# A change to a kernel

A Trainium2 kernel in raw Bass. Each change is traced through the code before it is run; then its result is given, and at the end why.

## The inputs

From the reference program:

~~~python
kernel_name = 'mk_perceiver_d1_seqx_r2_05b1f0'
~~~

The reference program's inputs, by name, type and shape:

~~~text
x: float32 [32, 32, 512]
ctx_1024: float32 [32, 257, 512]
mask_1x1xSxS2_ik0: int32 [1, 1, 32, 257]
L0_xattn_W_q: float32 [512, 512]
L0_xattn_b_q: float32 [512]
L0_xattn_W_k: float32 [512, 512]
L0_xattn_b_k: float32 [512]
L0_xattn_W_v: float32 [512, 512]
L0_xattn_b_v: float32 [512]
L0_xattn_W_o: float32 [512, 512]
L0_xattn_b_o: float32 [512]
L0_attn_Wq: float32 [512, 512]
L0_attn_Wk: float32 [512, 512]
L0_attn_Wv: float32 [512, 512]
L0_attn_Wg: float32 [512, 512]
L0_attn_bg: float32 [512]
L0_attn_Wo: float32 [512, 512]
L0_attn_bo: float32 [512]
L0_attn_ln_gamma: float32 [512]
L0_attn_ln_beta: float32 [512]
L0_ffn_W1: float32 [2048, 512]
L0_ffn_b1: float32 [2048]
L0_ffn_W2: float32 [512, 2048]
L0_ffn_b2: float32 [512]
~~~

## The kernel

This version passes the check below. Parts that the changes do not touch are left out, as marked.

~~~python
from contextlib import ExitStack
import numpy as np
import concourse.bass as bass
from concourse import mybir
ALU = mybir.AluOpType
ACT = mybir.ActivationFunctionType
AX_X = mybir.AxisListType.X
F32 = mybir.dt.float32
F32R = mybir.dt.float32r
BF16 = mybir.dt.bfloat16
I32 = mybir.dt.int32
RADD = bass.bass_isa.ReduceOp.add
P = 128
B, S, D = 32, 32, 512
KEYS = 257
KPAD = KEYS + 1
H, DH = 16, 32
C = D // P
HG = P // DH
T = B * S // P
SPT = P // S
FF = 2048
FC = FF // P
# ... lines 24 to 29 left out
BASE = 16512
def build_block(nc, x, ctx_t, last_t, mask, head_mask, ident, decay,
                w_xq, w_xk, w_xv, w_xo, w_q, w_k, w_v, w_g, w_o, w_1, w_2,
                b_xq, b_xk, b_xv, b_xo, b_g, b_o, gamma, beta, b_1, b_2, last_values, out):
    with ExitStack() as stack:
        def sb(name, shape, dt, offset):
            return nc.alloc_sbuf_tensor_at(name, [P] + shape, dt, offset=BASE + offset)
        def pair(name, shape, offset):
            size = 4 * int(np.prod(shape))
            return [sb(f"{name}_{p}", shape, F32R, offset + size * i) for i, p in enumerate(("high", "low"))]
        def sem(name):
            return stack.enter_context(nc.semaphore(name))
        K = 1024
        X = sb("X", [T, D], F32, 0)
        w1q = sb("w1q", [C, FF], BF16, 16 * K)
        w2q = sb("w2q", [FC, D], BF16, 32 * K)
        idf = sb("idf", [P], F32, 48 * K)
        idb = sb("idb", [P], BF16, 48 * K + 512)
        small_at = 48 * K + 768
        def vec(name, shape):
            nonlocal small_at
            t = sb(name, shape, F32, small_at)
# ... lines 52 to 62 left out
        hmask = vec("hmask", [HG])
        w_sums, w_pairs = vec("w_sums", [2, C]), vec("w_pairs", [2, 2])
# ... lines 65 to 67 left out
        lastT = vec("lastT", [C, B])
        U = 51 * K
        assert small_at <= U
        R = U + 80 * K
        END = 229344 - BASE
        wk, wv = pair("wk", [C, D], U), pair("wv", [C, D], U + 16 * K)
        qT = pair("qT", [C, B * S], U + 32 * K)
        OT = sb("OT", [C, B * S], F32, U + 64 * K)
        row_xo = sb("row_xo", [D], F32, U + 64 * K)
        xT, wxq = pair("xT", [C, B * S], R), pair("wxq", [C, D], R + 32 * K)
        stage = [sb(f"stage{i}", [C, D], F32, R + 48 * K + 8 * K * i) for i in range(2)]
        xn = sb("xn", [2, D], F32, R + 64 * K)
        vlast = sb("vlast", [D], F32, R + 68 * K)
        ctxs = [pair("ctx0", [C, KPAD], R), pair("ctx1", [C, KPAD], R + 8256)]
        kT = pair("kT", [C, KPAD], R + 16512)
        at = R + 24768
# ... lines 84 to 90 stand in the diff
        probs = sb("probs", [C, KEYS], F32, at)
# ... lines 92 to 99 stand in the diff
        dec = sb("dec", [HG, C, P], F32, R + 32 * K)
        row_b1 = sb("row_b1", [FF], F32, R + 40 * K)
        row_gamma, row_beta, row_bg, row_bo, row_b2 = (
            sb(f"row_{n}", [D], F32, R + 64 * K + 2 * K * m) for m, n in enumerate(("gamma", "beta", "bg", "bo", "b2")))
        tn, rT_sb = sb("tn", [D], F32, R), sb("rT_sb", [C, P], F32, R)
        tT = pair("tT", [C, P], R + 2 * K)
        q_sb, k_sb = sb("q_sb", [D], F32, R + 6 * K), sb("k_sb", [D], F32, R + 8 * K)
        tqT, tkT = sb("tqT", [C, P], F32, R + 10 * K), sb("tkT", [C, P], F32, R + 12 * K)
        gT = pair("gT", [C, P], R + 10 * K)
        v_sb, z_sb, th_sb = (sb(n, [D], F32, R + (14 + 2 * m) * K) for m, n in enumerate(("v_sb", "z_sb", "th_sb")))
        s_sb = sb("s_sb", [HG, C, P], F32, R + 20 * K)
        r_sb, y_sb = sb("r_sb", [D], F32, R + 28 * K), sb("y_sb", [D], F32, R + 30 * K)
        h_sb, hq = sb("h_sb", [FF], F32, R + 48 * K), sb("hq", [FF], BF16, R + 56 * K)
        hqT = sb("hqT", [FC, P], BF16, R + 60 * K)
        yq, yqT = sb("yq", [D], BF16, R + 74 * K), sb("yqT", [C, P], BF16, R + 75 * K)
        assert R + 76 * K <= END
        bank = [stack.enter_context(nc.psum_tensor(f"bank{i}", [P, 512], F32)) for i in range(8)]
        bank_b = {i: bank[i][:, :].bitcast(BF16) for i in (0, 5, 6)}
        x_landed, small_landed = sem("x_landed"), sem("small_landed")
        stage_landed = [sem("stage0_landed"), sem("stage1_landed")]
        weights_high, weights_low = sem("weights_high"), sem("weights_low")
        inputs_set, exponents_set, residual_biased = sem("inputs_set"), sem("exponents_set"), sem("residual_biased")
        x_stats, x_moments, x_veps, x_rstd = sem("x_stats"), sem("x_moments"), sem("x_veps"), sem("x_rstd")
        x_scaled, x_turned, xT_high, xT_low = sem("x_scaled"), sem("x_turned"), sem("xT_high"), sem("xT_low")
        last_projected, last_kept, last_stored = sem("last_projected"), sem("last_kept"), sem("last_stored")
        q_projected, q_high, q_low = sem("q_projected"), sem("q_high"), sem("q_low")
        context_landed, context_high, context_split = sem("context_landed"), sem("context_high"), sem("context_split")
        last_landed, heads_spread = [sem("last0_landed"), sem("last1_landed")], sem("heads_spread")
        keys_projected, keys_high, keys_low = sem("keys_projected"), sem("keys_high"), sem("keys_low")
        values_projected, values_kept = sem("values_projected"), sem("values_kept")
# ... lines 130 to 136 stand in the diff
        rows_landed = sem("rows_landed")
        t_stats, t_moments, t_veps, t_rstd = sem("t_stats"), sem("t_moments"), sem("t_veps"), sem("t_rstd")
        t_scaled, t_turned, tT_high, tT_low = sem("t_scaled"), sem("t_turned"), sem("tT_high"), sem("tT_low")
        t_projected, qkv_kept = sem("t_projected"), sem("qkv_kept")
        gates_biased, tanh_ready, gates_ready = sem("gates_biased"), sem("tanh_ready"), sem("gates_ready")
        qk_turned, tqT_kept, tkT_kept = sem("qk_turned"), sem("tqT_kept"), sem("tkT_kept")
        s_ready, s_decayed, retained = sem("s_ready"), sem("s_decayed"), sem("retained")
        rT_kept, r_turned = sem("rT_kept"), sem("r_turned")
        r_stats, r_moments, r_veps, r_rstd = sem("r_stats"), sem("r_moments"), sem("r_veps"), sem("r_rstd")
        r_scaled, r_shifted, r_gated = sem("r_scaled"), sem("r_shifted"), sem("r_gated")
        g_turned, gT_high, gT_low = sem("g_turned"), sem("gT_high"), sem("gT_low")
        r_projected, r_added, t_rebiased = sem("r_projected"), sem("r_added"), sem("t_rebiased")
        y_stats, y_moments, y_veps, y_rstd = sem("y_stats"), sem("y_moments"), sem("y_veps"), sem("y_rstd")
        y_scaled, y_step, y_rounded, y_ready = sem("y_scaled"), sem("y_step"), sem("y_rounded"), sem("y_ready")
        y_turned, yT_kept = sem("y_turned"), sem("yT_kept")
        hidden, h_biased, h_active = sem("hidden"), sem("h_biased"), sem("h_active")
        h_step, h_rounded, h_ready = sem("h_step"), sem("h_rounded"), sem("h_ready")
        h_turned, hT_kept = sem("h_turned"), sem("hT_kept")
        ffn_projected, ffn_biased, out_ready, stored = (
            sem("ffn_projected"), sem("ffn_biased"), sem("out_ready"), sem("stored"))
        block = stack.enter_context(nc.Block())
        def later(n):
            return not isinstance(n, int) or n >= 1
        def hold(dve, place, signal, value):
            dve.wait_ge(signal, value)
            dve.memset(carrier[:, place:place + 1], 0.0)
        def chunked(w):
            return w.rearrange("(c p) n -> p c n", p=P)
        def product(pe, to, left, right):
            for c in range(C):
                for i, j in ((0, 0), (0, 1), (1, 0)):
                    last = pe.matmul(to, left(i, c), right(j, c), start=(c == 0 and i + j == 0),
                                     stop=(c == C - 1 and i == 1))
            return last
        staged_weights = [(w_xq, wxq), (w_xk, wk), (w_xv, wv), (w_xo, wxo)] + [
            (w, wt[n]) for w, n in ((w_q, "q"), (w_k, "k"), (w_v, "v"), (w_g, "g"), (w_o, "o"))]
        small = [(idf[:, :], ident), (bxq[:, :], b_xq), (bxk[:, :], b_xk), (bxv[:, :], b_xv),
                 (hmask[:, :], head_mask), (lastT[:, :, :], last_t.rearrange("c p b -> p c b")),
                 (row_xo[:, :], b_xo.unsqueeze(0).broadcast_to([P, D]))]
        small += [(mask_i[S * j:S * (j + 1), :], mask) for j in range(HG)]
        tail_rows = [(dec[:, :, :, :], decay), (row_b1[:, :], b_1.unsqueeze(0).broadcast_to([P, FF]))]
        tail_rows += [(r[:, :], v.unsqueeze(0).broadcast_to([P, D])) for r, v in (
            (row_gamma, gamma), (row_beta, beta), (row_bg, b_g), (row_bo, b_o), (row_b2, b_2))]
# ... lines 180 to 182 left out
        S_BANK = (5, 6, 3, 1)
        UP_BANK = (5, 6, 3, 4)
        @block.sync
        def _(sp):
            def load_weight(n):
                if n >= 2:
                    sp.wait_ge(weights_low, n - 1)
                    if n == 4:
                        sp.wait_ge(last_projected, 1)
                sp.dma_start(stage[n % 2][:, :, :], chunked(staged_weights[n][0])).then_inc(stage_landed[n % 2], 16)
            sp.dma_start(X[:, :, :], x.rearrange("(t p) d -> p t d", p=P)).then_inc(x_landed, 16)
            load_weight(0)
            load_weight(1)
            load_weight(2)
# ... lines 197 to 220 stand in the diff
                load_weight(n)
            with sp.Fori(0, T) as t:
                sp.wait_ge(out_ready, t + 1)
                sp.dma_start(out[bass.ds(t * P, P), :], X[:, bass.ds(t, 1), :].rearrange("p t d -> p (t d)")).then_inc(stored, 16)
            sp.wait_ge(stored, 16 * T)
        @block.tensor
        def _(pe):
            pe.wait_ge(small_landed, 16 * len(small))
            for t in range(T):
# ... lines 230 to 232 left out
                for c in range(C):
                    last = pe.transpose(bank[t % 2][:, c * P:(c + 1) * P], xn[:, t % 2, c * P:(c + 1) * P], idf[:, :])
                last.then_inc(x_turned, 1)
            staged_ready(pe, 2)
            for c in range(C):
                last = pe.matmul(bank[2][0:B, :], lastT[:, c, :], stage[0][:, c, :], start=(c == 0), stop=(c == C - 1))
            last.then_inc(last_projected, 1)
            pe.wait_ge(weights_low, 1)
            pe.wait_ge(xT_low, T)
            for n in range(2 * C):
                half, g = n // C, n % C
                if n >= C:
                    pe.wait_ge(q_low, n - C + 1)
                product(pe, bank[4 + n % 4][:, :], lambda i, c: wxq[i][:, c, g * P:(g + 1) * P],
                        lambda j, c: xT[j][:, c, half * 512:(half + 1) * 512]).then_inc(q_projected, 1)
            pe.wait_ge(weights_low, 3)
            def project_keys(b, par):
                pe.wait_ge(context_split, b + 1)
                for m in range(C):
                    if m == 0 and later(b):
                        pe.wait_ge(keys_low, 4 * b)
                    if m in (1, 2) and later(b):
# ... lines 255 to 257 left out
                    product(pe, bank[m % 3][:, 0:KPAD], lambda i, c: wk[i][:, c, m * P:(m + 1) * P],
                            lambda j, c: ctxs[par][j][:, c, :]).then_inc(keys_projected, 1)
            def project_values(b, par, half):
                pe.wait_ge(keys_low, 4 * b + 2 + half)
                product(pe, bank[1 + half][:, :], lambda i, c: ctxs[par][i][:, c, half * P:(half + 1) * P],
                        lambda j, c: wv[j][:, c, :]).then_inc(values_projected, 1)
            def score(b, par):
# ... lines 265 to 271 stand in the diff
                                         kT[j][:, g, :], start=(i + j == 0), stop=(i == 1))
                    last.then_inc(scores_ready, 1)
            def turn(b):
                pe.wait_ge(probs_ready, 4 * b + 4)
                for half in range(2):
                    for g in range(C):
# ... lines 278 to 314 stand in the diff
                if t >= 2:
                    pe.wait_ge(o_added, t - 1)
                product(pe, bank[t % 2][:, :], lambda i, c: oT[i][:, c, t * P:(t + 1) * P],
                        lambda j, c: wxo[j][:, c, :]).then_inc(o_projected, 1)
            pe.wait_ge(o_added, T)
            pe.wait_ge(weights_low, len(staged_weights))
            def turn_tokens(t):
                pe.wait_ge(t_scaled, t + 1)
                if later(t):
                    pe.wait_ge(gates_biased, t)
                for c in range(C):
                    last = pe.transpose(bank[2][:, c * P:(c + 1) * P], tn[:, c * P:(c + 1) * P], idf[:, :])
                last.then_inc(t_turned, 1)
            def project_tokens(t, n, ffn=True):
# ... lines 329 to 332 left out
                if n == 1 and later(t):
# ... lines 334 to 336 left out
                if n == 3 and later(t):
# ... lines 338 to 340 left out
            def turn_queries_keys(t):
                for n, source in enumerate((q_sb, k_sb)):
                    pe.wait_ge(qkv_kept, 3 * t + 1 + n)
                    for c in range(C):
                        last = pe.transpose(bank[n][:, c * P:(c + 1) * P], source[:, c * P:(c + 1) * P], idf[:, :])
                    last.then_inc(qk_turned, 1)
            def retention_scores(t):
                pe.wait_ge(tqT_kept, t + 1)
                pe.wait_ge(tkT_kept, t + 1)
                for j in range(HG):
                    if j == 2:
                        pe.wait_ge(qkv_kept, 3 * t + 3)
                    rows = slice(DH * j, DH * (j + 1))
                    for g in range(C):
                        last = pe.matmul(bank[S_BANK[j]][:, g * P:(g + 1) * P], tkT[rows, g, :], tqT[rows, g, :],
                                         start=True, stop=True)
                    last.then_inc(s_ready, 1)
            def retain(t, ffn=True):
                if ffn:
                    pe.wait_ge(ffn_biased, t - 1)
                for j in range(HG):
                    pe.wait_ge(s_decayed, 4 * t + j + 1)
                    for g in range(C):
                        h = HG * g + j
                        last = pe.matmul(bank[7][DH * j:DH * (j + 1), g * P:(g + 1) * P],
                                         v_sb[:, h * DH:(h + 1) * DH], s_sb[:, j, g, :], start=True, stop=True)
                last.then_inc(retained, 1)
            def turn_retained(t):
                pe.wait_ge(rT_kept, t + 1)
                for c in range(C):
                    last = pe.transpose(bank[7][:, c * P:(c + 1) * P], rT_sb[:, c, :], idf[:, :])
                last.then_inc(r_turned, 1)
            def turn_gated(t):
                pe.wait_ge(r_gated, t + 1)
                for c in range(C):
                    last = pe.transpose(bank[2][:, c * P:(c + 1) * P], r_sb[:, c * P:(c + 1) * P], idf[:, :])
                last.then_inc(g_turned, 1)
# ... lines 378 to 383 left out
            def turn_quantised(t):
                pe.wait_ge(y_ready, t + 1)
                for c in range(C):
                    last = pe.transpose(bank_b[0][:, c * P:(c + 1) * P], yq[:, c * P:(c + 1) * P], idb[:, :])
                last.then_inc(y_turned, 1)
            def feed_up(t, quarters):
                pe.wait_ge(yT_kept, t + 1)
                for n in quarters:
                    for c in range(C):
                        last = pe.matmul(bank[UP_BANK[n]][:, :], yqT[:, c, :], w1q[:, c, n * 512:(n + 1) * 512],
                                         start=(c == 0), stop=(c == C - 1))
                    last.then_inc(hidden, 1)
            def turn_hidden(t):
                for half in range(2):
                    pe.wait_ge(h_ready, 2 * t + 1 + half)
                    for c in range(FC // 2):
                        f = half * FC // 2 + c
                        last = pe.transpose(bank_b[5 + half][:, c * P:(c + 1) * P], hq[:, f * P:(f + 1) * P], idb[:, :])
                    last.then_inc(h_turned, 1)
            def feed_down(t):
                for f in range(FC):
                    if f % (FC // 2) == 0:
                        pe.wait_ge(hT_kept, 2 * t + 1 + f // (FC // 2))
                    last = pe.matmul(bank[7][:, :], hqT[:, f, :], w2q[:, f, :], start=(f == 0), stop=(f == FC - 1))
                last.then_inc(ffn_projected, 1)
            def tail(t, front=True, back=True, down=True, more=True):
# ... lines 410 to 428 left out
                if more:
# ... lines 430 to 443 left out
            with pe.Fori(2, T - 1) as t:
                tail(t)
            tail(T - 1, more=False)
            tail(T, front=False, more=False)
            tail(T + 1, front=False, back=False, more=False)
        @block.scalar
        def _(act):
            for dst, src in small:
                act.dma_start(dst, src).then_inc(small_landed, 16)
            def split_weight(n):
                staged_ready(act, n)
                act.activation(staged_weights[n][1][0][:, :, :], stage[n % 2][:, :, :], ACT.Copy).then_inc(weights_high, 1)
            split_weight(0)
            split_weight(1)
            act.wait_ge(small_landed, 16 * len(small))
            for t in range(T):
                act.wait_ge(x_turned, t + 1)
                act.activation(xT[0][:, :, t * P:(t + 1) * P], bank[t % 2][:, :].rearrange("p (c n) -> p c n", c=C),
# ... lines 462 to 468 stand in the diff
                act.activation(qT[0][:, g, half * 512:(half + 1) * 512], bank[4 + n % 4][:, :], ACT.Identity,
                               bias=bxq[:, g:g + 1]).then_inc(q_high, 1)
            def keep_keys(b, m):
                act.wait_ge(keys_projected, 4 * b + m + 1)
                act.activation(kT[0][:, m, :], bank[m % 3][:, 0:KPAD], ACT.Identity,
                               bias=bxk[:, m:m + 1]).then_inc(keys_high, 1)
            def exponentiate(b, g):
                act.wait_ge(scores_masked, 4 * b + g + 1)
                act.activation(probs[:, g, :], probs[:, g, :], ACT.Exp, bias=nmax[:, g:g + 1], scale=-1.0,
                               accum_out=rowsum[:, g:g + 1]).then_inc(exps_ready, 1)
            def keep_values(b, par, half):
# ... lines 480 to 489 stand in the diff
                    exponentiate(b - 1, 1)
                keep_keys(b, 0)
                if later(b):
                    exponentiate(b - 1, 2)
# ... lines 494 to 525 stand in the diff
                if n == 7:
                    act.wait_ge(o_projected, T)
                if n == 8:
                    act.wait_ge(o_low, C)
                split_weight(n)
            def tokens_high(t):
                act.wait_ge(t_turned, t + 1)
                act.activation(tT[0][:, :, :], bank[2][:, :].rearrange("p (c n) -> p c n", c=C), ACT.Copy).then_inc(tT_high, 1)
            def keep_projected(t, n):
                act.wait_ge(t_projected, 4 * t + n + 1)
                act.activation((q_sb, k_sb, v_sb)[n][:, :], bank[QKVG_BANK[n]][:, :], ACT.Copy).then_inc(qkv_kept, 1)
            def keep_queries_keys(t):
                for n, (to, kept) in enumerate(((tqT, tqT_kept), (tkT, tkT_kept))):
                    act.wait_ge(qk_turned, 2 * t + n + 1)
                    act.activation(to[:, :, :], bank[n][:, :].rearrange("p (c n) -> p c n", c=C), ACT.Copy).then_inc(kept, 1)
# ... lines 541 to 545 left out
            def tail(t, front=True, back=True, down=True, more=True):
# ... lines 547 to 551 left out
                if back:
                    act.wait_ge(g_turned, t)
                    act.activation(gT[0][:, :, :], bank[2][:, :].rearrange("p (c n) -> p c n", c=C), ACT.Copy,
# ... lines 555 to 557 left out
                if down:
                    for half in range(2):
                        act.wait_ge(h_turned, 2 * (t - 2) + half + 1)
                        act.activation(hqT[:, half * FC // 2:(half + 1) * FC // 2, :],
                                       bank_b[5 + half][:, :].rearrange("p (c n) -> p c n", n=P), ACT.Copy).then_inc(hT_kept, 1)
# ... lines 563 to 566 left out
                if more:
                    tokens_high(t + 1)
                if back:
                    act.wait_ge(y_turned, t)
                    act.activation(yqT[:, :, :], bank_b[0][:, 0:D].rearrange("p (c n) -> p c n", c=C), ACT.Copy).then_inc(yT_kept, 1)
                if front:
                    act.wait_ge(retained, t + 1)
                    act.activation(rT_sb[:, :, :], bank[7][:, :].rearrange("p (g n) -> p g n", g=C), ACT.Copy).then_inc(rT_kept, 1)
# ... lines 575 to 583 left out
        def _(pool):
# ... lines 585 to 589 left out
            def invert_deviation(norm, eps, n, n_moments, moments, veps, rstd, t):
                _, mom, ve, rs = norm
                pool.wait_ge(moments, n_moments)
                pool.tensor_tensor(ve[:, 0:n], mom[:, 0:n, 1], eps[:, 0:n], ALU.add).then_inc(veps, 1)
# ... lines 594 to 598 left out
            pool.tensor_tensor(X[:, :, :], X[:, :, :], row_xo[:, :].unsqueeze(1).broadcast_to([P, T, D]),
                               ALU.add).then_inc(residual_biased, 1)
            pool.wait_ge(q_low, 2 * C)
            def spread_heads(b, par):
                if later(b - 1):
                    pool.wait_ge(scores_ready, 4 * (b - 1))
                for i in range(2):
                    source = qT[i][:, :, bass.ds(b * S, S)].bitcast(F32).unsqueeze(2).broadcast_to([P, C, HG, S])
                    pool.tensor_tensor(qbd[par][i][:, :, :, :], source,
                                       hmask[:, :].unsqueeze(1).unsqueeze(3).broadcast_to([P, C, HG, S]),
                                       ALU.mult).then_inc(heads_spread, 1)
# ... lines 610 to 613 left out
            def load_chunk(n):
                to = stage[n % 2][:, :, :] if chunks[n].ndim == 3 else flat[n % 2]
                pool.dma_start(to, chunks[n]).then_inc(ffn_landed[n % 2], 16)
            def chunk_ready(n):
                pool.wait_ge(ffn_landed[n % 2], 16 * (n // 2 + 1))
            def pass_chunk(n):
                pool.wait_ge(ffn_summed, n + 1)
# ... lines 621 to 631 left out
            def quantise_chunk(n):
                m = n - 8
                chunk_ready(n)
                at = flat[n % 2]
                to = w1q[:, m, :] if m < C else w2q[:, 4 * (m - C):4 * (m - C + 1), :].rearrange("p f d -> p (f d)")
                pool.tensor_scalar(at, at, w_inv[:, m // C:m // C + 1], ROUND, ALU.mult, ALU.add).then_inc(ffn_step, 1)
                pool.wait_ge(ffn_step, 3 * m + 1)
                pool.tensor_scalar(at, at, ROUND, 1.0, ALU.subtract, ALU.min).then_inc(ffn_step, 1)
                pool.wait_ge(ffn_step, 3 * m + 2)
                last = pool.tensor_scalar(to, at, -1.0, None, ALU.max).then_inc(ffn_step, 1)
# ... lines 642 to 665 left out
            def add_bias(t):
                pool.wait_ge(t_scaled, t + 1)
                at = X[:, bass.ds(t, 1), :].rearrange("p t d -> p (t d)")
                pool.tensor_tensor(at, at, row_bo[:, :], ALU.add).then_inc(t_rebiased, 1)
# ... lines 670 to 686 left out
        def _(dve):
# ... lines 688 to 692 left out
            dve.memset(raw[:, :, KEYS:KPAD], 0.0).then_inc(inputs_set, 1)
            dve.wait_ge(small_landed, 16 * len(small))
            dve.tensor_scalar(mbias_early[:, :], mask_i[:, :], 0, MASKED, ALU.is_equal, ALU.mult).then_inc(inputs_set, 1)
            dve.tensor_copy(idb[:, :], idf[:, :]).then_inc(inputs_set, 1)
# ... lines 697 to 705 left out
            def turned_low(t):
                dve.wait_ge(xT_high, t + 1)
                part = (slice(None), slice(None), slice(t * P, (t + 1) * P))
                dve.tensor_tensor(xT[1][part], bank[t % 2][:, :].rearrange("p (c n) -> p c n", c=C),
                                  xT[0][part].bitcast(F32), ALU.subtract).then_inc(xT_low, 1)
            for t in range(T):
                if t >= 2:
                    dve.wait_ge(x_turned, t - 1)
                dve.tensor_scalar(xn[:, t % 2, :], X[:, t, :], x_norm[1][:, t, 0:1], x_norm[3][:, t:t + 1],
                                  ALU.subtract, ALU.mult).then_inc(x_scaled, 1)
# ... lines 716 to 720 left out
            for n in range(2 * C):
                half, g = n // C, n % C
                dve.wait_ge(q_high, n + 1)
                part = (slice(None), g, slice(half * 512, (half + 1) * 512))
                dve.scalar_tensor_tensor(out=qT[1][part], in0=bank[4 + n % 4][:, :], scalar=bxq[:, g:g + 1],
                                         in1=qT[0][part].bitcast(F32), op0=ALU.add, op1=ALU.subtract).then_inc(q_low, 1)
# ... lines 727 to 729 left out
            def split_context(b, par):
                dve.wait_ge(context_landed, 16 * b + 16)
                if later(b - 1):
                    dve.wait_ge(values_projected, 2 * (b - 1))
                high, low = ctxs[par]
                dve.tensor_copy(high[:, :, :], raw[:, :, :]).then_inc(context_high, 1)
                dve.wait_ge(context_high, b + 1)
# ... lines 737 to 742 stand in the diff
                                         accum_out=nmax[:, g:g + 1]).then_inc(scores_masked, 1)
            def keep_keys_low(b, m):
                dve.wait_ge(keys_high, 4 * b + m + 1)
                dve.scalar_tensor_tensor(out=kT[1][:, m, :], in0=bank[m % 3][:, 0:KPAD], scalar=bxk[:, m:m + 1],
                                         in1=kT[0][:, m, :].bitcast(F32), op0=ALU.add, op1=ALU.subtract).then_inc(keys_low, 1)
            def invert_sums(b, pair_):
                dve.wait_ge(exps_ready, 4 * b + 2 * pair_ + 2)
                part = slice(2 * pair_, 2 * pair_ + 2)
                dve.reciprocal(rrow[:, part], rowsum[:, part]).then_inc(sums_inverted, 1)
# ... lines 752 to 764 stand in the diff
                normalise(b, 1)
# ... lines 766 to 772 stand in the diff
                keep_keys_low(b, 0)
                keep_keys_low(b, 1)
                if later(b):
                    invert_sums(b - 1, 0)
                    normalise(b - 1, 0)
                    normalise(b - 1, 1)
                keep_keys_low(b, 2)
                if later(b):
                    invert_sums(b - 1, 1)
                    normalise(b - 1, 2)
                    normalise(b - 1, 3)
                keep_keys_low(b, 3)
# ... lines 785 to 801 stand in the diff
                dve.scalar_tensor_tensor(out=oT[1][:, g, :], in0=OT[:, g, :], scalar=bxv[:, g:g + 1],
                                         in1=oT[0][:, g, :].bitcast(F32), op0=ALU.add, op1=ALU.subtract).then_inc(o_low, 1)
            split_weight(4)
            for t in range(T):
                dve.wait_ge(o_projected, t + 1)
                dve.tensor_tensor(X[:, t, :], X[:, t, :], bank[t % 2][:, :], ALU.add).then_inc(o_added, 1)
                if t in (2, 4):
# ... lines 809 to 813 left out
            def tile(t):
                return X[:, bass.ds(t, 1), :].rearrange("p t d -> p (t d)")
            def moments_of(source, norm, stats, moments, n, place):
                dve.bn_stats(norm[0][:, 0, :], source).then_inc(stats, 1)
                hold(dve, place, stats, n)
                dve.bn_aggr(norm[1][:, 0, :], norm[0][:, 0, :]).then_inc(moments, 1)
            def normalise_tokens(t):
                moments_of(tile(t), t_norm, t_stats, t_moments, t + 1, 4)
                dve.wait_ge(t_rstd, t + 1)
                dve.tensor_scalar(tn[:, :], tile(t), t_norm[1][:, 0, 0:1], t_norm[3][:, 0:1],
                                  ALU.subtract, ALU.mult).then_inc(t_scaled, 1)
# ... lines 825 to 828 left out
            def quantiser(scales, step, n, weight):
                dve.wait_ge(step, 4 * n + 1)
                dve.tensor_scalar(scales[:, 1:2], scales[:, 0:1], QUANT_EPS, 1.0 / QB, ALU.max, ALU.mult).then_inc(step, 1)
                dve.wait_ge(step, 4 * n + 2)
                dve.reciprocal(scales[:, 2:3], scales[:, 1:2]).then_inc(step, 1)
                dve.tensor_scalar(scales[:, 3:4], scales[:, 1:2], w_scale[:, weight:weight + 1], None, ALU.mult).then_inc(step, 1)
                dve.wait_ge(step, 4 * n + 4)
            def quantise_tokens(t, between=None):
# ... lines 837 to 840 left out
                dve.tensor_scalar(y_sb[:, :], tile(t), y_norm[1][:, 0, 0:1], y_norm[3][:, 0:1],
                                  ALU.subtract, ALU.mult).then_inc(y_scaled, 1)
# ... lines 843 to 845 left out
                dve.tensor_scalar(y_sb[:, :], y_sb[:, :], y_quant[:, 2:3], ROUND, ALU.mult, ALU.add).then_inc(y_rounded, 1)
                dve.wait_ge(y_rounded, t + 1)
                dve.tensor_scalar(yq[:, :], y_sb[:, :], ROUND, QB, ALU.subtract, ALU.min).then_inc(y_ready, 1)
            def bias_hidden(t, n):
                part = slice(n * 512, (n + 1) * 512)
                dve.wait_ge(hidden, 4 * t + n + 1)
                dve.scalar_tensor_tensor(out=h_sb[:, part], in0=bank[UP_BANK[n]][:, :], scalar=y_quant[:, 3:4],
                                         in1=row_b1[:, part], op0=ALU.mult, op1=ALU.add).then_inc(h_biased, 1)
            def gate(t):
                dve.wait_ge(t_projected, 4 * t + 4)
                dve.tensor_tensor(z_sb[:, :], bank[QKVG_BANK[3]][:, :], row_bg[:, :], ALU.add).then_inc(gates_biased, 1)
            def finish_gate(t):
                dve.wait_ge(tanh_ready, t + 1)
                dve.scalar_tensor_tensor(out=z_sb[:, :], in0=th_sb[:, :], scalar=1.0, in1=z_sb[:, :],
                                         op0=ALU.add, op1=ALU.mult).then_inc(gates_ready, 1)
            def decay_scores(t):
                for j in range(HG):
                    dve.wait_ge(s_ready, 4 * t + j + 1)
                    dve.tensor_tensor(s_sb[:, j, :, :], bank[S_BANK[j]][:, :].rearrange("p (c n) -> p c n", c=C),
                                      dec[:, j, :, :], ALU.mult).then_inc(s_decayed, 1)
# ... lines 866 to 869 left out
            def quantise_hidden(t, half):
                part = slice(half * FF // 2, (half + 1) * FF // 2)
                dve.tensor_scalar(h_sb[:, part], h_sb[:, part], h_quant[:, 2:3], ROUND, ALU.mult, ALU.add).then_inc(h_rounded, 1)
                dve.wait_ge(h_rounded, 2 * t + half + 1)
                dve.tensor_scalar(hq[:, part], h_sb[:, part], ROUND, QB, ALU.subtract, ALU.min).then_inc(h_ready, 1)
            def scale_retained(t):
# ... lines 876 to 878 left out
                dve.scalar_tensor_tensor(out=r_sb[:, :], in0=bank[7][:, :], scalar=r_norm[1][:, 0, 0:1],
                                         in1=row_gamma[:, :], op0=ALU.subtract, op1=ALU.mult).then_inc(r_scaled, 1)
            def gate_retained(t):
                dve.wait_ge(r_rstd, t + 1)
                dve.wait_ge(r_scaled, t + 1)
                dve.scalar_tensor_tensor(out=r_sb[:, :], in0=r_sb[:, :], scalar=r_norm[3][:, 0:1],
                                         in1=row_beta[:, :], op0=ALU.mult, op1=ALU.add).then_inc(r_shifted, 1)
                dve.wait_ge(r_shifted, t + 1)
                dve.wait_ge(gates_ready, t + 1)
                dve.tensor_tensor(r_sb[:, :], r_sb[:, :], z_sb[:, :], ALU.mult).then_inc(r_gated, 1)
            def add_forward(t):
                part = h_sb[:, 0:D]
                dve.wait_ge(ffn_projected, t + 1)
                dve.scalar_tensor_tensor(out=part, in0=bank[7][:, :], scalar=h_quant[:, 3:4],
                                         in1=row_b2[:, :], op0=ALU.mult, op1=ALU.add).then_inc(ffn_biased, 1)
                dve.wait_ge(ffn_biased, t + 1)
                dve.tensor_tensor(tile(t), tile(t), part, ALU.add).then_inc(out_ready, 1)
# ... lines 896 to 901 left out
            def add_retained(t):
                dve.wait_ge(r_projected, t + 1)
                dve.wait_ge(t_rebiased, t + 1)
                dve.tensor_tensor(tile(t), tile(t), bank[4][:, :], ALU.add).then_inc(r_added, 1)
                hold(dve, 7, r_added, t + 1)
            def tail(t, front=True, back=True, down=True, more=True):
# ... lines 908 to 922 left out
                if more:
# ... lines 924 to 934 left out
                if more:
# ... lines 936 to 940 left out
            with dve.Fori(2, T - 1) as t:
                tail(t)
            tail(T - 1, more=False)
            tail(T, front=False, more=False)
            tail(T + 1, front=False, back=False, more=False)
def shape_constants():
    ident = np.eye(P, dtype=np.float32)
    head_mask = np.repeat(np.eye(HG, dtype=np.float32), DH, axis=0)
    gammas = 1.0 - 2.0 ** (-5.0 - np.arange(H, dtype=np.float64))
    s, t = np.meshgrid(np.arange(P), np.arange(P), indexing="ij")
    seen = (s // S == t // S) & (t >= s)
    decay = np.where(seen[None], gammas[:, None, None] ** np.maximum(t - s, 0)[None], 0.0) / np.sqrt(float(DH))
    decay = decay.reshape(C, HG, P, P).transpose(2, 1, 0, 3)
    return ident, head_mask, np.ascontiguousarray(decay.astype(np.float32))
def layout(inputs):
# ... lines 956 to 970 stand in the diff
    return {n: np.ascontiguousarray(a) for n, a in arrays.items()}
def kernel(**inputs):
    import concourse.bacc as bacc
    from concourse.bass_utils import run_bass_kernel_spmd
    arrays = layout(inputs)
# ... lines 976 to 982 stand in the diff
    return r.results[0]["out"].reshape(B, S, D)
~~~

## The check

Each version is built for the chip and then run in the instruction-level simulator with its race detector on. The run must end, and the outputs must be finite and agree with the reference within bounds. A version can fail by a data race, a semaphore race, a deadlock, NaN or inf, wrong values, a read of memory that it has not written, or a refusal by the build. The simulator fills memory that was never written with NaN and refuses most reads of bytes that still belong to an earlier tile.

## Change 1, to the kernel above

~~~diff
--- before.py
+++ after.py
@@ -84,7 +84,8 @@
         vals = sb("vals", [2, 2, D], F32, at)
         qbd = [pair("qbd0", [C, HG, S], at + 8 * K), pair("qbd1", [C, HG, S], at + 12 * K)]
         pT = sb("pT", [2, C, P], F32, at + 16 * K)
-        pT_last = sb("pT_last", [C, P], F32, at + 20 * K)
+        last_part, o_sb = sb("last_part", [C, DH], F32, at + 20 * K), sb("o_sb", [C, DH], F32, at + 20 * K + 512)
+        v_last = [sb(f"v_last{i}", [C, DH], F32, at + 21 * K + 512 * i) for i in range(2)]
         mbias = sb("mbias", [KEYS], F32, at + 22 * K)
         assert at + 22 * K + 4 * KEYS <= R + 48 * K
         at = R + 64 * K
@@ -92,8 +93,7 @@
         mask_i = sb("mask_i", [KEYS], I32, at + 6208 + 4128)
         mbias_early = sb("mbias_early", [KEYS], F32, at + 6208 + 4128 + 1056)
         raw = sb("raw", [C, KPAD], F32, at + 6208)
-        v_last = [sb("v_last0", [D], F32, at + 4160), sb("v_last1", [D], F32, at + 6208 + 4128)]
-        assert at + 6208 + 4128 + 2 * K <= END
+        assert at + 6208 + 4128 + 1056 + 4 * KEYS <= END
         wxo = pair("wxo", [C, D], U + 48 * K)
         oT = pair("oT", [C, B * S], R)
         wt = {n: pair("w" + n, [C, D], U + 16 * K * m) for m, n in enumerate("qkvgo")}
@@ -130,7 +130,8 @@
         scores_ready, scores_masked, exps_ready = sem("scores_ready"), sem("scores_masked"), sem("exps_ready")
         sums_inverted, probs_ready = sem("sums_inverted"), sem("probs_ready")
         probs_turned, probs_kept = sem("probs_turned"), sem("probs_kept")
-        mixed, mixed_kept = sem("mixed"), sem("mixed_kept")
+        last_weighed, mixed, mixed_kept = sem("last_weighed"), sem("mixed"), sem("mixed_kept")
+        mixed_turned, OT_kept = sem("mixed_turned"), sem("OT_kept")
         ffn_landed = [sem("ffn0_landed"), sem("ffn1_landed")]
         ffn_summed, ffn_step, ffn_scaled = sem("ffn_summed"), sem("ffn_step"), sem("ffn_scaled")
         o_high, o_low, o_projected, o_added = sem("o_high"), sem("o_low"), sem("o_projected"), sem("o_added")
@@ -197,24 +198,28 @@
             sp.wait_ge(inputs_set, 2)
             sp.dma_start(raw[:, :, 0:KEYS], ctx_t[:, :, 0, :].rearrange("c p k -> p c k")).then_inc(context_landed, 16)
             sp.wait_ge(last_kept, 1)
-            sp.dma_start(last_values, vlast[0:B, :]).then_inc(last_stored, 16)
+            sp.dma_start(last_values, vlast[0:B, :].rearrange("b (j w) -> b j w", j=HG)).then_inc(last_stored, 16)
             sp.wait_ge(last_stored, 16)
-            sp.dma_start(v_last[0][0:1, :], last_values[0:1, :]).then_inc(last_landed[0], 16)
+            def load_last(b, par):
+                sp.dma_start(v_last[par][:, :, :],
+                             last_values[bass.ds(b, 1), :, :].rearrange("b j w -> (b j) w").unsqueeze(1).broadcast_to(
+                                 [HG, S, C * DH])).then_inc(last_landed[par], 16)
+            load_last(0, 0)
             def load(b, par):
                 sp.wait_ge(context_split, b)
                 sp.dma_start(raw[:, :, 0:KEYS],
                              ctx_t[:, :, bass.ds(b, 1), :].rearrange("c p b k -> p c (b k)")).then_inc(context_landed, 16)
                 if later(b - 1):
-                    sp.wait_ge(mixed, b - 1)
-                sp.dma_start(v_last[par][0:1, :], last_values[bass.ds(b, 1), :]).then_inc(last_landed[par], 16)
+                    sp.wait_ge(last_weighed, b - 1)
+                load_last(b, par)
             load(1, 1)
-            with sp.Fori(0, B // 2 - 1) as i:
-                load(2 * i + 2, 0)
-                load(2 * i + 3, 1)
+            with sp.Fori(1, B // 2) as i:
+                load(2 * i, 0)
+                load(2 * i + 1, 1)
             sp.wait_ge(ffn_step, 24)
             for n in range(3, 5):
                 load_weight(n)
-            sp.wait_ge(mixed, B)
+            sp.wait_ge(OT_kept, B)
             for dst, src in tail_rows:
                 sp.dma_start(dst, src).then_inc(rows_landed, 16)
             for n in range(5, len(staged_weights)):
@@ -265,7 +270,7 @@
                 pe.wait_ge(heads_spread, 2 * b + 2)
                 pe.wait_ge(keys_low, 4 * b + 4)
                 if later(b):
-                    pe.wait_ge(probs_kept, 3 * b)
+                    pe.wait_ge(probs_kept, 2 * b)
                 for g in range(C):
                     for i, j in ((0, 0), (0, 1), (1, 0)):
                         last = pe.matmul(bank[4 + g][:, 0:KPAD], qbd[par][i][:, g, :, :].rearrange("p j q -> p (j q)"),
@@ -278,37 +283,44 @@
                         last = pe.transpose(bank[4 + half][:, g * P:(g + 1) * P],
                                             probs[:, g, half * P:(half + 1) * P], idf[:, :])
                     last.then_inc(probs_turned, 1)
-                for g in range(C):
-                    last = pe.transpose(bank[6][0:1, g * P:(g + 1) * P], probs[:, g, KEYS - 1:KEYS], idf[:, :])
-                last.then_inc(probs_turned, 1)
-            def mix(b, par, nth):
-                pe.wait_ge(probs_kept, 3 * b + 3)
+            def mix(b, par):
+                pe.wait_ge(probs_kept, 2 * b + 2)
                 pe.wait_ge(values_kept, 2 * b + 2)
-                pe.wait_ge(last_landed[par], 16 * nth + 16)
                 if later(b):
                     pe.wait_ge(mixed_kept, b)
                 for g in range(C):
-                    to, own = bank[3][:, g * P:(g + 1) * P], slice(g * P, (g + 1) * P)
                     for half in range(2):
-                        pe.matmul(to, vals[:, par, half, own], pT[:, half, g, :], start=(half == 0), stop=False)
-                    last = pe.matmul(to, v_last[par][0:1, own], pT_last[0:1, g, :], start=False, stop=True)
+                        for j in range(HG):
+                            h = HG * g + j
+                            last = pe.matmul(bank[3][DH * j:DH * (j + 1), g * DH:(g + 1) * DH],
+                                             pT[:, half, g, j * S:(j + 1) * S], vals[:, par, half, h * DH:(h + 1) * DH],
+                                             start=(half == 0), stop=(half == 1))
                 last.then_inc(mixed, 1)
-            def sequence(b, par, nth):
+            def turn_mixed(b):
+                pe.wait_ge(mixed_kept, b + 1)
+                if b > 0 if isinstance(b, int) else False:
+                    pe.wait_ge(OT_kept, b)
+                pe.transpose(bank[3][:, P:2 * P], o_sb[:, :, :].rearrange("p g w -> p (g w)"), idf[:, :]).then_inc(mixed_turned, 1)
+            def sequence(b, par):
                 project_keys(b, par)
+                if later(b - 1):
+                    turn_mixed(b - 2)
                 project_values(b, par, 0)
                 if later(b):
                     turn(b - 1)
                 project_values(b, par, 1)
                 if later(b):
-                    mix(b - 1, 1 - par, nth)
+                    mix(b - 1, 1 - par)
                 score(b, par)
-            sequence(0, 0, 0)
-            with pe.Fori(0, B // 2 - 1) as i:
-                sequence(2 * i + 1, 1, i)
-                sequence(2 * i + 2, 0, i)
-            sequence(B - 1, 1, B // 2 - 1)
+            sequence(0, 0)
+            sequence(1, 1)
+            with pe.Fori(1, B // 2) as i:
+                sequence(2 * i, 0)
+                sequence(2 * i + 1, 1)
+            turn_mixed(B - 2)
             turn(B - 1)
-            mix(B - 1, 1, B // 2 - 1)
+            mix(B - 1, 1)
+            turn_mixed(B - 1)
             pe.wait_ge(weights_low, 4)
             pe.wait_ge(o_low, C)
             for t in range(T):
@@ -462,7 +474,8 @@
                                ACT.Copy).then_inc(xT_high, 1)
             split_weight(2)
             act.wait_ge(last_projected, 1)
-            act.activation(vlast[0:B, :], bank[2][0:B, :], ACT.Copy).then_inc(last_kept, 1)
+            act.activation(vlast[0:B, :].rearrange("b (j g w) -> b g j w", j=HG, g=C),
+                           bank[2][0:B, :].rearrange("b (g j w) -> b g j w", g=C, j=HG), ACT.Copy).then_inc(last_kept, 1)
             for n in range(2 * C):
                 half, g = n // C, n % C
                 act.wait_ge(q_projected, n + 1)
@@ -480,10 +493,13 @@
                 act.wait_ge(values_projected, 2 * b + half + 1)
                 act.activation(vals[:, par, half, :], bank[1 + half][:, :], ACT.Copy).then_inc(values_kept, 1)
             def keep_turned(b):
-                for n, to in enumerate((pT[:, 0, :, :], pT[:, 1, :, :], pT_last[0:1, :, :])):
-                    act.wait_ge(probs_turned, 3 * b + n + 1)
-                    rows = 1 if n == 2 else P
-                    act.activation(to, bank[4 + n][0:rows, :].rearrange("p (g n) -> p g n", g=C), ACT.Copy).then_inc(probs_kept, 1)
+                for half in range(2):
+                    act.wait_ge(probs_turned, 2 * b + half + 1)
+                    act.activation(pT[:, half, :, :], bank[4 + half][:, :].rearrange("p (g n) -> p g n", g=C), ACT.Copy).then_inc(probs_kept, 1)
+            def keep_output(b):
+                act.wait_ge(mixed_turned, b + 1)
+                act.activation(OT[:, :, bass.ds(b * S, S)], bank[3][:, P:2 * P].rearrange("p (j q) -> p j q", j=HG),
+                               ACT.Copy).then_inc(OT_kept, 1)
             def sequence(b, par):
                 if later(b):
                     exponentiate(b - 1, 0)
@@ -494,32 +510,36 @@
                     exponentiate(b - 1, 3)
                 for m in range(1, C):
                     keep_keys(b, m)
+                if later(b - 1):
+                    keep_output(b - 2)
                 keep_values(b, par, 0)
                 if later(b):
                     keep_turned(b - 1)
                 keep_values(b, par, 1)
-            def sum_magnitudes(i, k):
-                act.wait_ge(ffn_landed[k], 16 * i + 16)
+            def sum_magnitudes(n, k):
+                act.wait_ge(ffn_landed[k], 8 * (n - k) + 16)
                 flat = stage[k][:, :, :].rearrange("p c n -> p (c n)")
                 act.activation(flat, flat, ACT.Abs,
-                               accum_out=w_sums[:, :, :].rearrange("p m c -> p (m c)")[:, bass.ds(2 * i + k, 1)]).then_inc(ffn_summed, 1)
+                               accum_out=w_sums[:, :, :].rearrange("p m c -> p (m c)")[:, bass.ds(n, 1)]).then_inc(ffn_summed, 1)
             sequence(0, 0)
-            with act.Fori(0, C) as i:
-                sum_magnitudes(i, 0)
+            sequence(1, 1)
+            with act.Fori(1, C + 1) as i:
+                sum_magnitudes(2 * i - 2, 0)
+                sequence(2 * i, 0)
+                sum_magnitudes(2 * i - 1, 1)
                 sequence(2 * i + 1, 1)
-                sum_magnitudes(i, 1)
-                sequence(2 * i + 2, 0)
-            with act.Fori(C, B // 2 - 1) as i:
+            with act.Fori(C + 1, B // 2) as i:
+                sequence(2 * i, 0)
                 sequence(2 * i + 1, 1)
-                sequence(2 * i + 2, 0)
-            sequence(B - 1, 1)
+            keep_output(B - 2)
             for g in range(C):
                 exponentiate(B - 1, g)
             act.wait_ge(q_low, 2 * C)
             act.wait_ge(heads_spread, 2 * B)
             split_weight(3)
             keep_turned(B - 1)
-            act.wait_ge(mixed_kept, B)
+            keep_output(B - 1)
+            act.wait_ge(OT_kept, B)
             for g in range(C):
                 act.activation(oT[0][:, g, :], OT[:, g, :], ACT.Identity, bias=bxv[:, g:g + 1]).then_inc(o_high, 1)
             for n in range(4, len(staged_weights)):
@@ -737,6 +757,8 @@
                 dve.tensor_tensor(low[:, :, :], raw[:, :, :], high[:, :, :].bitcast(F32),
                                   ALU.subtract).then_inc(context_split, 1)
             def mask_scores(b, g):
+                if g == 0 and later(b):
+                    hold(dve, 5, last_weighed, b)
                 hold(dve, g, scores_ready, 4 * b + g + 1)
                 dve.tensor_tensor_reduce(out=probs[:, g, :], in0=bank[4 + g][:, 0:KEYS], in1=mbias[:, :], scale=-SCALE,
                                          scalar=BIG, op0=ALU.add, op1=ALU.min,
@@ -752,13 +774,18 @@
             def normalise(b, g):
                 dve.wait_ge(sums_inverted, 2 * b + g // 2 + 1)
                 dve.tensor_scalar(probs[:, g, :], probs[:, g, :], rrow[:, g:g + 1], None, ALU.mult).then_inc(probs_ready, 1)
+            def weigh_last(b, par, nth):
+                dve.wait_ge(last_landed[par], 16 * nth + 16)
+                if later(b):
+                    dve.wait_ge(mixed_kept, b)
+                hold(dve, 6, probs_ready, 4 * b + 4)
+                dve.tensor_tensor(last_part[:, :, :], v_last[par][:, :, :],
+                                  probs[:, :, KEYS - 1:KEYS].broadcast_to([P, C, DH]), ALU.mult).then_inc(last_weighed, 1)
             def keep_mixed(b):
+                dve.wait_ge(last_weighed, b + 1)
                 dve.wait_ge(mixed, b + 1)
-                for j in range(HG):
-                    rows = slice(DH * j, DH * (j + 1))
-                    own = bank[3][rows, :].rearrange("p (g j q) -> p g j q", g=C, j=HG)[:, :, j, :]
-                    last = dve.tensor_copy(OT[rows, :, bass.ds(b * S, S)], own)
-                last.then_inc(mixed_kept, 1)
+                dve.tensor_tensor(o_sb[:, :, :], last_part[:, :, :], bank[3][:, 0:P].rearrange("p (g w) -> p g w", g=C),
+                                  ALU.add).then_inc(mixed_kept, 1)
             def softmax(b):
                 invert_sums(b, 0)
                 normalise(b, 0)
@@ -766,7 +793,7 @@
                 invert_sums(b, 1)
                 normalise(b, 2)
                 normalise(b, 3)
-            def sequence(b, par, more=True):
+            def sequence(b, par, nth, more=True):
                 if later(b):
                     for g in range(C):
                         mask_scores(b - 1, g)
@@ -785,17 +812,21 @@
                 if more:
                     split_context(b + 1, 1 - par)
                 if later(b):
+                    weigh_last(b - 1, 1 - par, nth + par - 1)
                     keep_mixed(b - 1)
             split_context(0, 0)
-            sequence(0, 0)
-            with dve.Fori(0, B // 2 - 1) as i:
-                sequence(2 * i + 1, 1)
-                sequence(2 * i + 2, 0)
-            sequence(B - 1, 1, more=False)
+            sequence(0, 0, 0)
+            sequence(1, 1, 0)
+            with dve.Fori(1, B // 2 - 1) as i:
+                sequence(2 * i, 0, i)
+                sequence(2 * i + 1, 1, i)
+            sequence(B - 2, 0, B // 2 - 1)
+            sequence(B - 1, 1, B // 2 - 1, more=False)
             for g in range(C):
                 mask_scores(B - 1, g)
             softmax(B - 1)
             split_weight(3)
+            weigh_last(B - 1, 1, B // 2 - 1)
             keep_mixed(B - 1)
             for g in range(C):
                 dve.wait_ge(o_high, g + 1)
@@ -956,15 +987,17 @@
     f = {n: np.asarray(a) for n, a in inputs.items()}
     ident, head_mask, decay = shape_constants()
     ctx = f["ctx_1024"]
+    def by_place(a):
+        return a.reshape(C, HG, DH, -1).transpose(1, 0, 2, 3).reshape(D, -1)
     turned = ctx.transpose(2, 0, 1).reshape(C, P, B, KEYS)
     arrays = {
         "x": f["x"].reshape(B * S, D), "ctx_t": turned, "last_t": turned[:, :, :, KEYS - 1],
         "mask": f["mask_1x1xSxS2_ik0"].reshape(S, KEYS), "head_mask": head_mask, "ident": ident, "decay": decay,
-        "w_xq": f["L0_xattn_W_q"], "w_xk": f["L0_xattn_W_k"], "w_xv": f["L0_xattn_W_v"], "w_xo": f["L0_xattn_W_o"],
+        "w_xq": f["L0_xattn_W_q"], "w_xk": f["L0_xattn_W_k"], "w_xv": f["L0_xattn_W_v"], "w_xo": by_place(f["L0_xattn_W_o"]),
         "w_q": f["L0_attn_Wq"], "w_k": f["L0_attn_Wk"], "w_v": f["L0_attn_Wv"], "w_g": f["L0_attn_Wg"],
         "w_o": f["L0_attn_Wo"], "w_1": f["L0_ffn_W1"].T, "w_2": f["L0_ffn_W2"].T,
         "b_xq": f["L0_xattn_b_q"].reshape(C, P).T, "b_xk": f["L0_xattn_b_k"].reshape(C, P).T,
-        "b_xv": f["L0_xattn_b_v"].reshape(C, P).T, "b_xo": f["L0_xattn_b_o"], "b_g": f["L0_attn_bg"],
+        "b_xv": by_place(f["L0_xattn_b_v"]).reshape(C, P).T, "b_xo": f["L0_xattn_b_o"], "b_g": f["L0_attn_bg"],
         "b_o": f["L0_attn_bo"], "gamma": f["L0_attn_ln_gamma"], "beta": f["L0_attn_ln_beta"],
         "b_1": f["L0_ffn_b1"], "b_2": f["L0_ffn_b2"],
     }
@@ -976,7 +1009,7 @@
     nc = bacc.Bacc("TRN2", target_bir_lowering=False, num_devices=1)
     args = {n: nc.dram_tensor(f"in_{n}", a.shape, mybir.dt.from_np(a.dtype), kind="ExternalInput").ap()
             for n, a in arrays.items()}
-    last_values = nc.dram_tensor("last_values", (B, D), F32, kind="Internal").ap()
+    last_values = nc.dram_tensor("last_values", (B, HG, C * DH), F32, kind="Internal").ap()
     out = nc.dram_tensor("out", (B * S, D), F32, kind="ExternalOutput").ap()
     build_block(nc, last_values=last_values, out=out, **args)
     r = run_bass_kernel_spmd(nc, [{f"in_{n}": a for n, a in arrays.items()}], core_ids=[0])
~~~

### Trace

1. Hunks in order.
- SBUF map: `pT_last` goes. `last_part` and `o_sb` sit at `at + 20K`, and `v_last0/1` at `at + 21K`. The old `v_last` above `R + 64K` goes.
- Semaphores `last_weighed`, `mixed_turned` and `OT_kept` are new.
- SP: `last_values` becomes (B, HG, 128), `load_last` broadcasts each row over S partitions, and loops start at 1. The waits are now on `last_weighed` and `OT_kept`.
- PE: `probs_kept` counts 2 per b, `mix` swaps its operands into bank 3 columns 0:128, and `turn_mixed` writes bank 3 columns 128:256.
- ACT: the `vlast` copy is permuted, `keep_turned` has two halves, `keep_output` is added, `sum_magnitudes` is re-indexed.
- DVE: holds at places 5 and 6, `weigh_last`, new `keep_mixed`, `nth` arguments.
- Host: `by_place` is applied to `w_xo` and `b_xv`, and the DRAM shape changes.

2. Accumulation in `mix`. The order is g, half, j. For g=0, half 0 starts quadrants 0, 1, 2, 3 at columns 0:32, then half 1 adds in each. In one quadrant the start at g=1 comes only after g=0's stop. A start clears bits in its bank and quadrant but leaves the data, so finished columns stay. Output partitions 32j match the 32-wide `pT` slice. This closes.

3. Could PE write bank 3 while ACT's `keep_output` reads it? In ACT's sequence b, `keep_output(b-2)` precedes `keep_turned(b-1)`. `mix(b-1)` waits for `probs_kept` 2b, which that later ACT instruction supplies, and the Trainium skill gives ScalarE a strict FIFO queue. For b=2: `keep_output(0)`, then `probs_kept` 3 and 4, then `mix(1)` waits for 4. At the end, `keep_output(B-2)` precedes `keep_turned(B-1)`, on whose 64 `mix(31)` waits. `turn_mixed(b-2)` waits for `mixed_kept` b-1, after DVE's read. No overlap.

4. Can the new order deadlock? PE sequence 2: `turn_mixed(0)` needs `mixed_kept` 1, from DVE's sequence 1 end, which needs `mix(0)` in PE's sequence 1. ACT `keep_output(0)` then follows `mixed_turned` 1. `mask_scores(b, 0)` holds on `last_weighed` b, supplied by `weigh_last(b-1)` at the end of DVE's sequence b; `mask_scores(b)` runs in sequence b+1. No cycle.

5. `nth` on DVE. At b=1 (par 1, nth 0), `weigh_last(0, 0, 0)` waits for 16. At b=2 (par 0, nth 1), `weigh_last(1, 1, 0)` waits for 16. At b=31, `weigh_last(30, 0, 15)` waits for 256. The last is slot 1 with nth 15, 256. Slot reuse: `load_last(2, 0)` follows `last_weighed` 1. Each slot has at most one load in flight. Counts agree.

6. `sum_magnitudes(n, k)`: n=0 waits for 16; n=7, k=1 gives 8·6+16 = 64, the fourth landing of slot 1. Correct.

7. Layout. `o_sb` has partition (j, q) and free (g, w). Its transpose has partition (g, w) and free (j, q), stored at `OT[:, j, b*S+q]`. Chunk j, row (g, w) is `by_place`'s order, and bias and `w_xo` follow it. `vlast` in (j, g, w), repeated on S partitions for each j, meets `last_part` (g, w). Values agree. The DMA sees [128, 4, 32] against [4, 32, 128], both 16384 elements; whether the builder insists on equal shapes is not printed.

8. Space: `at` = R + 24768. `last_part` 45248..45760, `o_sb` ..46272, `v_last0` ..46784, `v_last1` ..47296, and `mbias` starts at 24768 + 22528 = 47296. It ends at 48324, under 49152. The upper assert: 65536 + 6208 + 4128 + 1056 + 1028 = 77956 from R; R is BASE-relative 51K + 80K = 134144, sum 212100, and END is 229344 - 16512 = 212832. It fits.

9. Who else owns R + 46272..46784? `wxq = pair(..., R + 32*K)` has two tiles of 8192 bytes: high 32768..40960, low 40960..49152. So `v_last0` lies inside `wxq[1]`, at byte 5312 of its row: c = 2, columns 304 to 431. Before the change `v_last0` was at R + 64K + 4160, outside `wxq`.

10. When is `v_last0` first written? SP waits for `inputs_set` 2, starts the `raw` load, waits for `last_kept` 1, stores `vlast`, waits for `last_stored` 16, then runs `load_last(0, 0)`. These lines print with no further wait. `last_kept` comes from ACT's copy of bank 2, placed before ACT's loop over `q_projected`.

11. When is `wxq[1]` last read? After `last_projected`, PE waits for `weights_low` 1 and `xT_low` T, then runs eight products. Each reads `wxq[1][:, c, g*P:(g+1)*P]` for every c through the pair (1, 0). For c=2, g=2 covers columns 256..383 and g=3 covers 384..511, i.e. n = 2, 3, 6, 7. Products n ≥ 4 wait for `q_low` as well, which itself follows ACT's `q_high`, after `last_kept`. Thus n = 6 and 7 certainly execute after `last_kept`, and nothing makes SP await them.

12. Is there an indirect closure? `inputs_set` 2 is raised from DVE's setup, at the `raw` memset and `mbias_early`, neither after a projection. `last_stored` concerns only the store. For n=6 to precede the DMA, SP would need `q_projected`, `q_low` or a signal that follows from them; for the DMA to precede it, PE would need `last_landed`, directly or through another engine, and it no longer waits for it at all. So the pair is unordered either way. By contrast `load_last(1, 1)` waits for `context_split` 1, which DVE produces after its `q_low` loop, so slot 1 is safe.

13. Size of the window: about two DMA fixed costs of 2 µs each follow `last_kept`, while 96 matmuls of 512 columns at roughly 0.2 µs are about 20 µs. The landing can fall during the projections, and would also spoil part of q. The race exists whatever the timing.

14. Remaining places. `last_part`, `o_sb` and `pT` are first written after scores, hence after `q_low`. `OT` overlays `row_xo`, but Pool's residual add precedes `heads_spread`, which the scores await. Tail rows wait for `OT_kept` B. The carrier's width is left out, so places 5 and 6 cannot be checked, though place 7 is used elsewhere.

15. Weighing: one certain fault stands, the DMA into `v_last0` against PE's reads of `wxq[1]`, near the start of the run. Wrong values could follow from it, but the detector should name the unordered access first. A shape refusal at build is a smaller risk. The forecast is a data race.

Verdict before the run: it fails with a data race (chance of passing: 4 in 100).

### Result

The version failed with a data race.

~~~text
RaceCondition: Single-core race (core 0)
READ(wxq_low_102) without proper synchronization with prior op WRITE(v_last0_121) that updates last0_landed to 16, but this READ only waited on last0_landed >= 0. The prior op is SDMA packets on HWDGE queue of SP (qSPDynamicHW) engines 0,1,2,3 (#6 on engine 0).
Prior Instruction I-183 :  SP DMACopy wait:S[last_stored]>=16 out=[dt.float32@v_last0_121_set:[[128, 128], [1, 1], [1, 128]]] in=[dt.float32@last_values_set:[[128, 4], [0, 32], [1, 128]]] queue=qSPDynamicHW mode=Copy oob_is_err=True cce_op=AluOpType.bypass single_packet=False ant_dge_precooked=False  update:S[last0_landed]+=16
Current Instruction I-358 :  PE Matmult out=[dt.float32@bank6_set:[[512, 128], [1, 512]]] in=[dt.float32r@xT_high_99_set+2048:[[4096, 128], [1, 512]], dt.float32r@wxq_low_102_set+1280:[[2048, 128], [1, 128]]] start_tensor_calc=False stop_tensor_calc=False tile_size=(128, 128) tile_position=(0, 0) 
~~~

## Trying a fix

Steps 9 to 12 found this: I-183 is `load_last(0, 0)` writing `v_last0`, waiting only on `last_stored`; I-358 is a q product reading `wxq_low`, with last0_landed waited to 0. SP must wait for all eight products, `q_projected` 2 * C, before this first load.

~~~diff
--- before.py
+++ after.py
@@ -205,4 +205,5 @@
                              last_values[bass.ds(b, 1), :, :].rearrange("b j w -> (b j) w").unsqueeze(1).broadcast_to(
                                  [HG, S, C * DH])).then_inc(last_landed[par], 16)
+            sp.wait_ge(q_projected, 2 * C)
             load_last(0, 0)
             def load(b, par):
~~~

The eighth increment follows every PE read of `wxq[1]`, so the load becomes ordered after them. No deadlock is expected: the products need only loads that SP has already issued. `v_last1`, the only other DMA-written tile there, already waits through `context_split`. Space and landing counts stay as they were. What remains is a later fault hidden by this one, perhaps in Pool's left-out chunk order or the carrier's holds. Chance of passing: 86 in 100.

The patched version passed the check.

The run confirms that the wait orders the first load after the projections and that nothing else fails the check; the patched version was not run on a chip. It cures the fault and gives up overlap of that load with the products. "must wait" is too strong: moving `v_last` clear of `wxq` would also do. Two forecast claims are false: "the only other DMA-written tile there" omits `row_b1` at `R + 40 * K`, which waits for `OT_kept` B, and "only loads that SP has already issued" omits ACT's `small` loads.

## Why change 1 failed

Before the change no such wait was needed here: `v_last` lay above R + 64K, outside `wxq`.

A chip would be exposed too: DMA and PE are independent, and a landing before the reads replaces query weights with value data. The damage itself was not run.

The trace in hindsight. The trace's forecast of a data race was right, and steps 9 to 12 decided it. The message confirms the overlap and the missing wait. Step 14 leaves the `carrier` width open, although `hold(dve, 7, r_added, t + 1)` in the kernel that passed already shows that places 5 and 6 exist. The patched version keeps the `load_last` shapes and the holds at places 5 and 6, so its pass settles, for this check, the builder-shape doubt of step 7 and the place doubt of step 14.

To carry over. When a buffer moves in a hand-made SBUF map, list every tensor that owns the new bytes in any phase. For its first write, a DMA here, find the order, by a chain of waits or explicit drains, that puts it after the last read or write of each earlier owner. Do the same for the first write of each later owner against the buffer's own last use.
